# A change to a kernel

A Trainium2 kernel in raw Bass. Each change is traced through the code before it is run; then its result is given, and at the end why.

## The inputs

From the reference program:

~~~python
kernel_name = 'mk_adj_preln_d2_adj_r2_4a2ce2'
_drawn_inputs = setup_inputs
def setup_inputs(seed: int=0):
    np.random.seed(seed)
    _w = jnp.asarray
    def _rec_inputs():
        import jax
        import jax.numpy as jnp
        _gk = jax.random.key(seed)
        x = -0.0005207 + 1.001 * jax.random.normal(jax.random.fold_in(_gk, 1), (4096, 128), jnp.float32)
        _w = (1.0 + jnp.arange(4096, dtype=jnp.float32)) ** (-0.5)
        _w = _w / _w.mean()
        _pij = jnp.clip(0.000488281 * _w[:, None] * _w[None, :], 0.0, 1.0)
        _a = jax.random.uniform(jax.random.fold_in(_gk, 2), (4096, 4096)) < _pij
        adj = _a.astype(jnp.int32)
        return (x, adj)
    x, adj = _rec_inputs()
    def _L0_gnn_setup():
        import jax, jax.numpy as jnp
        import numpy as np
        ALPHA = 0.2
        MASK_VAL = -9000000000000000.0
        key = jax.random.key(seed)
        k1, k2, k3, k4 = jax.random.split(key, 4)
        N, Fin, Fout = (4096, 128, 128)
        h = jax.random.normal(k1, (N, Fin), dtype=jnp.float32)
        adj = jax.random.randint(k2, (N, N), 0, 2, dtype=jnp.int32)
        W = jax.random.normal(k3, (Fin, Fout), dtype=jnp.float32) * 0.06
        a = jax.random.normal(k4, (2 * Fout, 1), dtype=jnp.float32) * 0.06
        return {'h': h, 'adj': adj, 'W': W, 'a': a}
    _L0_gnn_all = _L0_gnn_setup()
    _L0_gnn_in = {k: v for k, v in _L0_gnn_all.items() if k in ('W', 'a')}
    del _L0_gnn_all
    def _L1_gnn_setup():
        import jax, jax.numpy as jnp
        import numpy as np
        ALPHA = 0.2
        NEG_FILL = -9000000000000000.0
        key = jax.random.key(seed)
        k_h, k_adj, k_W, k_a = jax.random.split(key, 4)
        N, D_IN, D_OUT = (4096, 128, 128)
        h = jax.random.normal(k_h, (N, D_IN), dtype=jnp.float32)
        adj = jax.random.randint(k_adj, (N, N), 0, 2, dtype=jnp.int32)
        W = jax.random.normal(k_W, (D_IN, D_OUT), dtype=jnp.float32) * (1.414 * np.sqrt(2.0 / (D_IN + D_OUT)))
        a = jax.random.normal(k_a, (2 * D_OUT, 1), dtype=jnp.float32) * (1.414 * np.sqrt(2.0 / (2 * D_OUT + 1)))
        return {'h': h, 'adj': adj, 'W': W, 'a': a}
    _L1_gnn_all = _L1_gnn_setup()
    _L1_gnn_in = {k: v for k, v in _L1_gnn_all.items() if k in ('W', 'a')}
    del _L1_gnn_all
    return {'x': x, 'adj': adj, 'L0_gnn_W': _L0_gnn_in['W'], 'L0_gnn_a': _L0_gnn_in['a'], 'L1_gnn_W': _L1_gnn_in['W'], 'L1_gnn_a': _L1_gnn_in['a']}
def setup_inputs(seed=0):
    import zlib
    import numpy as np
    out = dict(_drawn_inputs(seed))
    spreads = {}
    factors = {}
    for name, (base, spread) in spreads.items():
        noise = np.random.default_rng([zlib.crc32(name.encode()), seed]).standard_normal(out[name].shape)
        drawn = base * np.exp(spread * noise) if base else spread * noise
        out[name] = jnp.asarray(drawn.astype(out[name].dtype))
    for name, factor in factors.items():
        out[name] = (out[name] * factor).astype(out[name].dtype)
    return out
~~~

## The kernel

This version passes the check below. Parts that the changes do not touch are left out, as marked.

~~~python
from contextlib import ExitStack
import concourse.bass as bass
from concourse import mybir
P = 128
ALPHA = 0.2
MASKED = 9.0e15
EPS = 1e-5
BYTES = 4
GROUP = BYTES * P
BITS = (0x08, 0x10, 0x20, 0x40)
BIT_VALUE = (2.0 ** -6, 2.0 ** -5, 2.0 ** -3, 2.0)
ALL_BITS = 0x78787878
BLOCK_TILES = 4
BLOCK = BLOCK_TILES * P
LOW_SCALE = 2048.0
T_MAX = 6.0
V_BOUND = 10.0
DEN_UNIT = 16.0
TINY = 1e-30
HUGE = 1e30
ALU = mybir.AluOpType
ACT = mybir.ActivationFunctionType
AX = mybir.AxisListType
# ... lines 24 to 27 left out
U32 = mybir.dt.uint32
U8 = mybir.dt.uint8
I8 = mybir.dt.int8
def word(bit):
    return bit * 0x01010101
class Ticks:
    def __init__(self, eng, semaphore, step):
        self.eng, self.semaphore, self.step = eng, semaphore, step
        self.value = eng.alloc_register()
        eng.reg_mov(self.value, step)
    def wait(self, value):
        if isinstance(value, int):
            return self.eng.wait_ge(self.semaphore, value)
        self.eng.wait_ge(self.semaphore, self.value)
        self.eng.reg_add(self.value, self.value, self.step)
def fast_layer(ctx, nc, layer, x_in, adj, w_in, a_in, out, mem, before=None):
    first = layer == 0
    n = adj.shape[0]
    tiles = n // P
    blocks = n // BLOCK
# ... lines 48 to 50 left out
    HALF = n // 2
    W = 2 * (P + 1)
# ... lines 53 to 56 left out
    def sem(name):
        return ctx.enter_context(nc.semaphore(f"layer{layer}_{name}"))
    at = [0]
    def take(w):
        at[0] += w
        return small[:, at[0] - w:at[0]]
    wa = take(2)
    mean_rep = take(P)
# ... lines 65 to 86 left out
    def place(region, width):
        buf, start = regions[region]
        regions[region][1] += width
        return buf[:, start:start + width]
    w_sb = place("early", P)
    a_rep = place("early", 2 * P)
# ... lines 93 to 104 left out
    PAIR = 2 * (P + 1) + 2
    at_v = 4 * BYTES * (P + 1)
    v_sb = [spare2[:, at_v + 2 * r * PAIR:at_v + 2 * (r + 1) * PAIR].rearrange("p (a c) -> p a c", a=2)
            for r in range(2)]
    v_psum = [acc[:, r, :, :] for r in range(2)] if first else [mem["tr_banks"]] * 2
    X_PARTS = 4
    if first:
        LN_PARTS = [range(tiles // X_PARTS), range(tiles // X_PARTS, tiles)]
    else:
        cuts = [0] + [b * BLOCK_TILES for b in (blocks - 3, blocks - 1, blocks)]
        LN_PARTS = [range(*pair) for pair in zip(cuts, cuts[1:])]
    LN_STEPS = 13
    EARLY_GROUPS = 0 if first else 3
    def early_groups(c):
        done = 2 * (c - (blocks - 3)) + 1
        return range(done, min(done + 2, EARLY_GROUPS))
    w2_ready = sem("w2_ready")
    n2_ready = sem("n2_ready")
# ... lines 123 to 143 left out
    ready = sem("ready")
    adj_in = [[sem(f"adj_in_{name}{h}") for h in range(2)] for name in ("pool", "act")]
    packed = [sem("packed_pool"), sem("packed_act")]
    transposed = sem("transposed")
    combined = sem("combined")
# ... lines 149 to 162 left out
    POOL, SCALAR = 0, 1
    POOL_TILE = 2
    ACT_TILES = (0, 1, 3)
    dve_bytes = ((0, 1), (0,)) if first else ((0,), (0,))
    act_bytes = [[byte for byte in range(BYTES) if byte not in mine] for mine in dve_bytes]
    def compared(by, b, g):
        whole, odd = g // 2, g % 2
        per_pair = len(by[0]) + len(by[1])
        return b * (groups // 2 * per_pair) + (whole * per_pair + len(by[0]) + odd * len(by[1]))
    def act_tile(b, k):
        return b * 3 + (ACT_TILES.index(k % BLOCK_TILES) + 3 * (k // BLOCK_TILES))
    def prologue_steps(eng, step):
        with eng.Fori(0, blocks // 2 - 2) as i:
            for r in range(2):
                step(i * 2 + r, i, r)
        for c in range(blocks - 4, blocks):
            step(c, c // 2, c % 2)
    def stages(eng, stage, next_layer):
        stage(-1, 1, first, first, True, False, None)
        stage(0, 0, first, first, True, True, None)
        with eng.Fori(0, blocks // 2 - 2) as i:
            stage(i * 2 + 1, 1, first, first, True, True, None)
            stage(i * 2 + 2, 0, first, first, True, True, None)
        stage(blocks - 3, 1, first, False, True, True, None)
        stage(blocks - 2, 0, False, False, True, True, next_layer)
        stage(blocks - 1, 1, False, False, False, True, next_layer)
    def sync(sp):
        if before:
            sp.wait_ge(before["transposed"], tiles + 2)
        sp.dma_start(w_sb, w_in).then_inc(loaded, 16)
        sp.dma_start(a_rep, a_in.rearrange("c o -> o c").broadcast_to([P, 2 * P])).then_inc(loaded, 16)
        if first:
            for part in range(X_PARTS):
                of_part = slice(part * tiles // X_PARTS, (part + 1) * tiles // X_PARTS)
                sp.dma_start(x_sb[:, of_part, :], x_in.rearrange("(t p) f -> p t f", p=P)[:, of_part, :])\
                    .then_inc(x_loaded[part], 16)
            def load(who, tile, h):
                sp.dma_start(mem["adj_sb"][who][h][:, :], adj[bass.ds(tile * P, P), h * HALF:(h + 1) * HALF])\
                    .then_inc(adj_in[who][h], 16)
            def load_for_act(tile, m):
                for h in range(2):
                    sp.wait_ge(packed[SCALAR], m * 2 + (h - 1))
                    load(SCALAR, tile, h)
            def load_for_pool(tile, m, h):
                sp.wait_ge(packed[POOL], m * 2 + (h - 1))
                load(POOL, tile, h)
            for who, tile in ((SCALAR, 0), (POOL, POOL_TILE)):
                for h in range(2):
                    load(who, tile, h)
            with sp.Fori(0, blocks - 1) as b:
                load_for_act(b * 4 + 1, act_tile(b, 1))
                load_for_pool(b * 4 + (4 + POOL_TILE), b + 1, 0)
                load_for_act(b * 4 + 3, act_tile(b, 3))
                load_for_pool(b * 4 + (4 + POOL_TILE), b + 1, 1)
                load_for_act(b * 4 + 4, act_tile(b, 4))
            load_for_act(tiles - 3, act_tile(blocks - 1, 1))
            load_for_act(tiles - 1, act_tile(blocks - 1, 3))
        else:
            def store(row_tile, count):
                sp.wait_ge(x_done, row_tile + count)
                sp.dma_start(out[bass.ds(row_tile * P, count * P), :].rearrange("(t p) f -> p t f", p=P),
                             x_sb[:, bass.ds(row_tile, count), :]).then_inc(stored, 16)
            with sp.Fori(0, blocks - 1) as b:
                store(b * BLOCK_TILES, BLOCK_TILES)
            for row_tile in range(tiles - BLOCK_TILES, tiles):
                store(row_tile, 1)
            sp.wait_ge(stored, 16 * (blocks - 1 + BLOCK_TILES))
    def gpsimd(pool):
        if first:
            arrived = [Ticks(pool, adj_in[POOL][h], 16) for h in range(2)]
            with pool.Fori(0, blocks) as m:
                pool.wait_ge(transposed, m * 4 + (POOL_TILE - 4 + 3))
                for h in range(2):
                    arrived[h].wait(m * 16 + 16)
                    nc.gpsimd.tensor_scalar(mem["bytes"][POOL][:, h * HALF // 4:(h + 1) * HALF // 4].bitcast(U8),
                                            mem["adj_sb"][POOL][h][:, :], 0, 120.0, ALU.is_le, ALU.mult)\
                        .then_inc(packed[POOL], 1)
    def tensor_program(pe):
        def transpose_h(c, r):
            pe.wait_ge(norm_ready, c + 1)
            for k in range(BLOCK_TILES):
                last = nc.tensor.transpose(pro[:, 0, k * P:(k + 1) * P], norm[r][:, k * P:(k + 1) * P], ident[:, :])
            last.then_inc(h_psum, 1)
        def transpose_adj(tile, who, packed_halves):
            pe.wait_ge(packed[who], packed_halves)
            pe.wait_ge(combined, tile * 4 + 1)
            for w in range(words):
                last = nc.tensor.transpose(tr[:, w, :], mem["bytes"][who][:, w * P:(w + 1) * P], ident[:, :])
            last.then_inc(transposed, 1)
        def project(c, i, r):
            pe.wait_ge(hT_ready, c + 1)
            pe.wait_ge(v_ready, c + (1 if first else 2))
            for b in range(BYTES):
                o = (b % 2) * (P + 1)
                nc.tensor.matmul(v_psum[r][:, b // 2, o:o + P + 1], hT[r][:, b::BYTES], wx, start=True, stop=True)
            for k in range(BLOCK_TILES):
                last = nc.tensor.matmul(v_psum[r][:, k // 2, W + k % 2:W + k % 2 + 1], hT[r][:, k * P:(k + 1) * P],
                                        wa[:, 0:1], start=True, stop=True)
            last.then_inc(projected, 1)
            if not (isinstance(c, int) and c == blocks - 1):
                transpose_h(c + 1, 1 - r)
            if first and not isinstance(c, int):
                if r == 0:
                    transpose_adj(i, SCALAR, i * 2 + 2)
            elif first and c == blocks - 4:
                transpose_adj(POOL_TILE, POOL, 2)
            elif first and c == blocks - 3:
                transpose_adj(3, SCALAR, 6)
            elif first and c == blocks - 1:
                transpose_adj(4, SCALAR, 8)
            pe.wait_ge(s_kept, c + 1)
            nc.tensor.matmul(pro[:, 1, :], wa1_rep, hT[r], start=True, stop=True).then_inc(s_psum, 1)
        def multiply_early(some_groups):
            pe.wait_ge(parts_ready, 2 * some_groups.stop)
            multiply(0, 0, 0, some_groups)
        def prologue():
            pe.wait_ge(w2_ready, 1)
            nc.tensor.matmul(pro[:, 0, 0:P], ones[:, :], squares, start=True, stop=True).then_inc(n2_ready, 1)
            yield
            if first:
                pe.sem_inc(transposed, 2)
            else:
                pe.wait_ge(before["combined"], tiles * 4 + 1)
            transpose_h(0, 0)
            yield
            pe.wait_ge(w2_ready, 7)
            if first:
                prologue_steps(pe, project)
            else:
                for c in range(blocks):
                    project(c, c // 2, c % 2)
                    if c == blocks - 3:
                        pe.wait_ge(before["h_ready"], tiles + 2)
                        multiply_early(range(1))
                    if c > blocks - 3:
                        multiply_early(early_groups(c - 1))
                    yield
            pe.wait_ge(head, 2)
            nc.tensor.matmul(pro[:, 0, 0:P], h_rep, w_sb, start=True, stop=True).then_inc(mean_psum, 1)
        masks_built = Ticks(pe, masks_ready, 1)
        sums_read = Ticks(pe, h_ready, 1)
        def multiply(b, r, k, group_range):
            if 0 in group_range:
                sums_read.wait(b * BLOCK_TILES + (k + 1))
            for g in group_range:
                if k == 0:
                    masks_built.wait(b * groups + (g + 1))
                for byte in range(BYTES):
                    j = BYTES * g + byte
                    for sign in range(2):
                        mask = masks[r][sign][:, g, k * P:(k + 1) * P].bitcast(FP8)\
                            .rearrange("p (i b) -> p b i", b=BYTES)[:, byte, :]
                        last = nc.tensor.matmul(acc[:, k % 2, sign, 0:W], mask, parts[:, j, sign, :],
                                                start=(j == 0), stop=(j == tiles - 1))
            if groups - 1 in group_range:
                last.then_inc(acc_done, 1)
        def transpose_next(b, k, transposing):
            if transposing:
                tile = b * BLOCK_TILES + (2 * BLOCK_TILES + k)
                if k == POOL_TILE:
                    transpose_adj(tile, POOL, b * 2 + 6)
                else:
                    transpose_adj(tile, SCALAR, b * 6 + 2 * (act_tile(2, k) + 1))
        def stage(b, r, transposing, ahead, building, multiplying, next_layer):
            if not multiplying:
                pe.wait_ge(ready, 1)
            for k in range(BLOCK_TILES):
                if next_layer and b == blocks - 2 and k == 2:
                    next(next_layer)
                in_middle = isinstance(b, int) and b == 0 and k == 1
                if multiplying and not in_middle:
                    transpose_next(b, k, transposing)
                if in_middle:
                    multiply(b, r, k, range(groups // 2))
                    transpose_next(b, k, transposing)
                    multiply(b, r, k, range(groups // 2, groups))
                elif not multiplying:
                    if k > 0:
                        transpose_next(b, k, transposing)
                    multiply(0, 0, 0, range(max(2 * k - 1, EARLY_GROUPS),
                                            2 * k + 1 if k < BLOCK_TILES - 1 else groups))
                elif isinstance(b, int) and b == 0 and k == 0:
                    pass
                elif next_layer and b == blocks - 1:
                    multiply(b, r, k, range(groups // 2))
                    if k > 0:
                        next(next_layer)
                    multiply(b, r, k, range(groups // 2, groups))
                    if k < BLOCK_TILES - 1:
                        next(next_layer)
                else:
                    multiply(b, r, k, range(groups))
        def run_stages(next_layer):
            pe.reg_mov(masks_built.value, groups + 1)
            pe.reg_mov(sums_read.value, BLOCK_TILES + 1)
            stages(pe, stage, next_layer)
        return prologue(), run_stages
    def scalar_program(act):
        def weight_norm():
            act.wait_ge(w2_ready, 3)
            nc.scalar.activation(root, n2, ACT.Sqrt).then_inc(root_ready, 1)
        def deviations(part):
            of = slice(LN_PARTS[part].start, LN_PARTS[part].stop)
            act.wait_ge(ln, part * LN_STEPS + 8)
            nc.scalar.activation(std[:, of], var[:, of], ACT.Sqrt).then_inc(std_ready, 1)
        def compare_for(b, r):
            def compare(g):
                below_t = masks[1 - r][1][:, g, :].bitcast(I8).rearrange("p (i b) -> p b i", b=BYTES)
                for byte in act_bytes[g % 2]:
                    j = BYTES * g + byte
                    nc.scalar.activation(below_t[:, byte, :], s_rows[:, bass.ds(b * BLOCK + BLOCK, BLOCK)],
                                         ACT.Sign, bias=t_all[:, j:j + 1]).then_inc(signed, 1)
            return compare
        def pack(m, tile_before, halves=(0, 1)):
            if 0 in halves:
                act.wait_ge(transposed, tile_before + 3)
            for h in halves:
                act.wait_ge(adj_in[SCALAR][h], m * 16 + 16)
                nc.scalar.activation(mem["bytes"][SCALAR][:, h * HALF // 4:(h + 1) * HALF // 4].bitcast(U8),
                                     mem["adj_sb"][SCALAR][h][:, :], ACT.Relu, bias=127.0, scale=-127.0)\
                    .then_inc(packed[SCALAR], 1)
        def relu(c, r):
            act.wait_ge(h_psum, c + 1)
            act.wait_ge(root_ready, 1)
            nc.scalar.activation(hT[r], pro[:, 0, :], ACT.Relu, accum_out=h_sum[:, bass.ds(c, 1)])\
                .then_inc(hT_ready, 1)
        def copy_out(c, i, r):
            act.wait_ge(projected, c + 1)
            nc.scalar.activation(v_sb[r], v_psum[r][:, :, 0:PAIR], ACT.Copy).then_inc(v_ready, 1)
            act.wait_ge(bounded, c + 1)
            for k, slope in enumerate((1.0, ALPHA)):
                nc.scalar.activation(exps[r][:, k, :], t_low[r], ACT.Exp, scale=slope).then_inc(exp_t, 1)
            if not (isinstance(c, int) and c == blocks - 1):
                relu(c + 1, 1 - r)
            if first:
                if not isinstance(c, int):
                    pack(i + 1, i, (r,))
                elif c in (blocks - 3, blocks - 2):
                    pack(3, 3, (c - (blocks - 3),))
                elif c == blocks - 1:
                    pack(4, 4, (0,))
            for k in range(2):
                act.wait_ge(v_scaled, c * 2 + (k + 1))
                act.wait_ge(root_ready, 1)
                nc.scalar.activation(parts[:, bass.ds(c * BYTES, BYTES), k, 0:P + 1], scaled[r][:, k, :, :],
                                     ACT.Copy, scale=1.0 / LOW_SCALE).then_inc(hi_ready, 1)
            act.wait_ge(s_psum, c + 1)
            act.wait_ge(root_ready, 1)
            nc.scalar.activation(s_rows[:, bass.ds(c * BLOCK, BLOCK)], pro[:, 1, :], ACT.Copy).then_inc(s_kept, 1)
        def prologue():
            weight_norm()
            deviations(0)
            act.sem_inc(s_kept, 1)
            act.sem_inc(v_ready, 2)
            yield
            relu(0, 0)
            if first:
                pack(0, -1)
                deviations(1)
            yield
            if first:
                prologue_steps(act, copy_out)
            else:
                act.wait_ge(before["masks_ready"], blocks * groups)
                compare = compare_for(-1, 1)
                for c in range(blocks):
                    if c == 3:
                        deviations(1)
                    if c == blocks - 3:
                        compare(0)
                        deviations(2)
                    copy_out(c, c // 2, c % 2)
                    if c >= blocks - 3:
                        for g in early_groups(c):
                            compare(g)
                    yield
            act.wait_ge(head, 3)
            nc.scalar.activation(w4[:, :, 0], s_neg, ACT.Exp).then_inc(row_exp, 1)
            act.wait_ge(head, 4)
            nc.scalar.activation(w4[:, :, 2], tmp, ACT.Exp).then_inc(row_exp, 1)
        def stage(b, r, transposing, ahead, building, multiplying, next_layer):
            if not multiplying:
                act.wait_ge(ready, 1)
            compare_all = compare_for(b, r)
            def compare(g):
                if building and (EARLY_GROUPS if not multiplying else 0) <= g < groups:
                    compare_all(g)
            def pack_tile(k, halves=(0, 1)):
                tile = b * BLOCK_TILES + (2 * BLOCK_TILES + k)
                pack(b * 3 + act_tile(2, k), tile - (2 if k == 3 else 1), halves)
            compare(0)
            if transposing:
                pack_tile(1, (1,))
            compare(1)
            compare(2)
            for k in range(BLOCK_TILES):
                tile = b * BLOCK_TILES + k
                if multiplying:
                    act.wait_ge(den_steps, tile * 6 + 3)
                    nc.scalar.activation(fill, mean_rep, ACT.Copy, scale=flag).then_inc(fill_ready, 1)
                if ahead and k == 2 and multiplying:
                    pack_tile(BLOCK_TILES)
                if ahead and k == 3:
                    pack_tile(BLOCK_TILES + 1, (0,))
                if transposing and k < 2 and not multiplying:
                    pack_tile(3, (k,))
                compare(2 * k + 3)
                compare(2 * k + 4)
                if transposing and k < 2 and multiplying:
                    pack_tile(3, (k,))
                if ahead and k == 2 and not multiplying:
                    pack_tile(BLOCK_TILES)
                if multiplying:
                    act.wait_ge(h_ready, tile + 3)
                    nc.scalar.activation(e_buf, h_buf, ACT.Relu, scale=-1.0).then_inc(e_neg, 1)
                    act.wait_ge(e_neg, tile + 1)
                    nc.scalar.activation(e_buf, e_buf, ACT.Exp, scale=-1.0).then_inc(e_ready, 1)
                if next_layer and b == blocks - 2 and k == BLOCK_TILES - 1:
                    next(next_layer)
                if next_layer and b == blocks - 1 and k < BLOCK_TILES - 1:
                    for part in range(2):
                        next(next_layer)
                if building or multiplying:
                    act.wait_ge(ready, 1)
        return prologue(), lambda next_layer: stages(act, stage, next_layer)
    def vector_program(dve):
        def square_weights():
            dve.wait_ge(loaded, 32)
            nc.vector.tensor_tensor(squares, w_sb, w_sb, ALU.mult).then_inc(w2_ready, 1)
        def largest_norm():
            dve.wait_ge(n2_ready, 1)
            nc.vector.reduce_max(n2, pro[:, 0, 0:P], AX.X).then_inc(w2_ready, 1)
            dve.wait_ge(w2_ready, 2)
            nc.vector.tensor_scalar(mem["bad"][:, 2 * layer:2 * layer + 1], n2, HUGE, None, ALU.is_le)
            nc.vector.tensor_scalar(n2, n2, TINY, None, ALU.max).then_inc(w2_ready, 1)
        def weights():
            nc.vector.tensor_tensor(products, a_rep.rearrange("p (c f) -> p c f", c=2),
                                    w_sb.unsqueeze(1).broadcast_to([P, 2, P]), ALU.mult).then_inc(w2_ready, 1)
            dve.wait_ge(w2_ready, 4)
            nc.vector.reduce_sum(wa, products, AX.X).then_inc(w2_ready, 1)
# ... lines 503 to 511 left out
        def statistics(row_tiles, part=None):
            for t in row_tiles:
                if first and t % (tiles // X_PARTS) == 0:
                    dve.wait_ge(x_loaded[t * X_PARTS // tiles], 16)
                if before:
                    dve.wait_ge(before["x_done"], t + 1)
                last = nc.vector.bn_stats(stats[:, t, :], x_sb[:, t, :])
            if part is not None:
                last.then_inc(ln, 1)
        def layer_norm(part, meanwhile=None):
# ... lines 522 to 534 left out
            nc.vector.tensor_scalar(var_, var_, 1.0 / P, EPS, ALU.mult, ALU.add).then_inc(ln, 1)
            if meanwhile is not None:
                meanwhile()
            dve.wait_ge(std_ready, part + 1)
# ... lines 539 to 548 left out
        def mask_steps(b, r):
            nxt = b * groups + groups
            rows = bass.ds(b * BLOCK + BLOCK, BLOCK)
            def compare(g):
                below_t = masks[1 - r][1][:, g, :].bitcast(U8).rearrange("p (i b) -> p b i", b=BYTES)
                for byte in dve_bytes[g % 2]:
                    j = BYTES * g + byte
                    nc.vector.tensor_scalar(below_t[:, byte, :], s_rows[:, rows], neg_t[:, j:j + 1],
                                            float(BITS[g % 4]), ALU.is_lt, ALU.mult).then_inc(below, 1)
            def cut_neg(g):
                neg = masks[1 - r][1][:, g, :]
                dve.wait_ge(below, compared(dve_bytes, b + 1, g))
                dve.wait_ge(signed, compared(act_bytes, b + 1, g))
                nc.vector.scalar_tensor_tensor(neg, neg, word(BITS[g % 4]), bits[:, g // 4, rows],
                                               ALU.bitwise_and, ALU.bitwise_and).then_inc(neg_ready, 1)
            def cut_pos(g):
                dve.wait_ge(neg_ready, nxt + (g + 1))
                nc.vector.scalar_tensor_tensor(masks[1 - r][0][:, g, :], bits[:, g // 4, rows],
                                               word(BITS[g % 4]), masks[1 - r][1][:, g, :],
                                               ALU.bitwise_and, ALU.bitwise_xor).then_inc(masks_ready, 1)
            return compare, cut_neg, cut_pos
        def normalise(c, r):
            for k in range(BLOCK_TILES):
                t = c * BLOCK_TILES + k
                last = nc.vector.tensor_scalar(norm[r][:, k * P:(k + 1) * P],
                                               x_sb[:, bass.ds(t, 1), :].rearrange("p t f -> p (t f)"),
                                               mean[:, bass.ds(t, 1)], rstd[:, bass.ds(t, 1)],
                                               ALU.subtract, ALU.mult)
            last.then_inc(norm_ready, 1)
        def combine(tile, step):
            where = bits[:, :, bass.ds(tile * P, P)]
            came = tr[:, step::4, :].bitcast(U32)
            if step == 0:
                dve.wait_ge(transposed, tile + 3)
                nc.vector.tensor_scalar(where, came, word(BITS[0]), ALL_BITS, ALU.bitwise_and, ALU.bitwise_xor)\
                    .then_inc(combined, 1)
            else:
                dve.wait_ge(combined, tile * 4 + (step + 1))
                nc.vector.scalar_tensor_tensor(where, came, word(BITS[step]), where, ALU.bitwise_and,
                                               ALU.bitwise_xor).then_inc(combined, 1)
        def split(c, i, r):
# ... lines 590 to 596 left out
            nc.vector.tensor_copy(t_all[:, bass.ds(j, BYTES)].rearrange("p (a b) -> p a b", a=2), t_of)
            if not isinstance(c, int) or c < (blocks - 2 if first else blocks - 3):
                normalise(c + 2, r)
            dve.wait_ge(exp_t, c * 2 + 2)
# ... lines 601 to 605 left out
            for k in range(2):
                nc.vector.tensor_tensor(scaled[r][:, k, :, 0:P].rearrange("p (a b) f -> p a b f", a=2), v_of,
                                        exps[r][:, k, :].rearrange("p (a b) -> p a b", a=2).unsqueeze(3)
                                        .broadcast_to([P, 2, 2, P]), ALU.mult).then_inc(v_scaled, 1)
            tile = i if not isinstance(c, int) else {blocks - 4: POOL_TILE, blocks - 3: 3, blocks - 1: 4}.get(c)
            if first and (r == 0 if not isinstance(c, int) else tile is not None):
                for step in range(4):
                    combine(tile, step)
# ... lines 614 to 620 left out
        def prologue():
            dve.sem_inc(h_ready, 2)
            if first:
                square_weights()
                largest_norm()
                weights()
                dve.sem_inc(combined, 1)
                statistics(LN_PARTS[0], 0)
                layer_norm(0)
                for c in range(2):
                    normalise(c, c)
                statistics(LN_PARTS[1], 1)
                layer_norm(1)
                prologue_steps(dve, split)
            else:
                square_weights()
                statistics(range(0, 10))
                yield
                statistics(range(10, LN_PARTS[0].stop), 0)
                yield
                largest_norm()
                yield
                layer_norm(0)
                yield
                dve.wait_ge(before["acc_done"], (blocks - 1) * BLOCK_TILES)
                for c in range(2):
                    normalise(c, c)
                weights()
                yield
                compare, cut_neg, cut_pos = mask_steps(-1, 1)
                def build(*some_groups):
                    for g in some_groups:
                        compare(g)
                        cut_neg(g)
                        cut_pos(g)
                for c in range(blocks):
                    if c == 3:
                        statistics(LN_PARTS[1], 1)
                        layer_norm(1)
                    if c == blocks - 3:
                        statistics(LN_PARTS[2], 2)
                        layer_norm(2, lambda: build(0))
                        normalise(blocks - 1, 1)
                    split(c, c // 2, c % 2)
                    if c >= blocks - 3:
                        build(*early_groups(c))
                    yield
            finish_prologue()
        def finish_prologue():
# ... lines 670 to 673 left out
            dve.wait_ge(parts_ready, 2 * blocks)
            if not EARLY_GROUPS:
                nc.vector.tensor_scalar(neg_t, t_all, -1.0, None, ALU.mult)
            nc.vector.tensor_scalar(s_neg, s_col, 1.0 - ALPHA, 0.0, ALU.mult, ALU.min).then_inc(head, 1)
            nc.vector.tensor_scalar(tmp, s_col, ALPHA - 1.0, 0.0, ALU.mult, ALU.min).then_inc(head, 1)
            nc.vector.scalar_tensor_tensor(mean, t_all, -1.0, t_all, ALU.mult, ALU.max).then_inc(head, 1)
            dve.wait_ge(head, 5)
            nc.vector.tensor_scalar(mean, mean, T_MAX, None, ALU.is_le).then_inc(head, 1)
            dve.wait_ge(head, 6)
            nc.vector.tensor_reduce(mem["bad"][:, 2 * layer + 1:2 * layer + 2], mean, axis=AX.X, op=ALU.min)\
# ... lines 684 to 690 left out
            nc.vector.tensor_scalar(w4k, w4, k_v, None, ALU.mult).then_inc(ready, 1)
        def stage(b, r, transposing, ahead, building, multiplying, next_layer):
            compare, cut_neg, cut_pos = mask_steps(b, r)
            def row(k):
                return b * BLOCK_TILES + k
            def weigh_sums(k):
                dve.wait_ge(acc_done, row(k) + 1)
                w_t = w4[:, bass.ds(row(k), 1), :].rearrange("p t (a b) -> p (t a) b", a=2)
                nc.vector.tensor_tensor(den4.rearrange("p (a b) -> p a b", a=2), acc[:, k % 2, :, P:W:P + 1], w_t,
                                        ALU.mult).then_inc(den_steps, 1)
            def add_sums(k):
                dve.wait_ge(den_steps, row(k) * 6 + 1)
                nc.vector.reduce_sum(den, den4, AX.X).then_inc(den_steps, 1)
            def guard(k):
                dve.wait_ge(den_steps, row(k) * 6 + 2)
                nc.vector.tensor_scalar(flag, den, 0.0, None, ALU.is_equal).then_inc(den_steps, 1)
                nc.vector.tensor_scalar(den, den, TINY, None, ALU.max).then_inc(den_steps, 1)
            def invert(k):
                dve.wait_ge(den_steps, row(k) * 6 + 4)
                nc.vector.reciprocal(rec, den).then_inc(den_steps, 1)
            def row_factors(k):
                wk_t = w4k[:, bass.ds(row(k), 1), :].rearrange("p t k -> p (t k)")
                dve.wait_ge(den_steps, row(k) * 6 + 5)
                nc.vector.tensor_scalar(w4r, wk_t, rec, None, ALU.mult).then_inc(den_steps, 1)
            def average(k, m):
                o = (m % 2) * (P + 1)
                if m == 0:
                    dve.wait_ge(den_steps, row(k) * 6 + 6)
                    dve.wait_ge(fill_ready, row(k) + 1)
                else:
                    dve.wait_ge(h_steps, row(k) * 3 + m)
                nc.vector.scalar_tensor_tensor(h_buf, acc[:, k % 2, m // 2, o:o + P], w4r[:, m:m + 1],
                                               h_buf if m else fill, ALU.mult, ALU.add)\
                    .then_inc(h_steps if m < 3 else h_ready, 1)
            def elu(k):
                dve.wait_ge(e_ready, row(k) + 1)
                nc.vector.scalar_tensor_tensor(e_buf, e_buf, -1.0, h_buf, ALU.add, ALU.max).then_inc(up_ready, 1)
            def update(k):
                x_t = x_sb[:, bass.ds(row(k), 1), :].rearrange("p t f -> p (t f)")
                dve.wait_ge(up_ready, row(k) + 1)
                nc.vector.tensor_tensor(x_t, x_t, e_buf, ALU.add).then_inc(x_done, 1)
            def build(g, *steps):
                if building and (EARLY_GROUPS if not multiplying else 0) <= g < groups:
                    for step in steps:
                        step(g)
            def combine_tile(k, step):
                if transposing if k < BLOCK_TILES else ahead:
                    combine(b * BLOCK_TILES + (2 * BLOCK_TILES + k), step)
            unfinished = multiplying and not (isinstance(b, int) and b == 0)
            build(0, compare)
            if unfinished:
# ... lines 742 to 745 left out
            build(0, cut_pos)
            if next_layer and b == blocks - 1:
                next(next_layer)
            for k in range(BLOCK_TILES):
                g = 2 * k + 1
                if multiplying:
                    weigh_sums(k)
                build(g, compare)
                if multiplying:
                    add_sums(k)
                    if k:
                        elu(k - 1)
                    guard(k)
                    if k:
                        update(k - 1)
                    invert(k)
                build(g, cut_neg)
                if multiplying:
                    row_factors(k)
                late = not multiplying
                if not late:
                    combine_tile(k + 1, 0)
                for m in range(4):
                    if multiplying:
                        average(k, m)
                    if m < 3 and not late:
                        combine_tile(k + 1, m + 1)
                build(g, cut_pos)
                build(g + 1, compare, cut_neg, cut_pos)
                if late:
                    for step in range(4):
                        combine_tile(k + 1, step)
                if next_layer:
                    for part in range(1 if b == blocks - 2 or k == 0 else 2 if k < BLOCK_TILES - 1 else 0):
                        next(next_layer)
            if isinstance(b, int) and b == blocks - 1:
                elu(BLOCK_TILES - 1)
                update(BLOCK_TILES - 1)
        return prologue(), lambda next_layer: stages(dve, stage, next_layer)
    return {"sync": sync, "gpsimd": gpsimd, "tensor": tensor_program, "scalar": scalar_program, "vector": vector_program,
            "transposed": transposed, "combined": combined, "acc_done": acc_done, "masks_ready": masks_ready,
            "x_done": x_done, "h_ready": h_ready}
def fast_path(nc, x_in, adj, weights, out, mems):
    with ExitStack() as ctx:
        one = fast_layer(ctx, nc, 0, x_in, adj, *weights[0], out, mems[0])
        two = fast_layer(ctx, nc, 1, x_in, adj, *weights[1], out, mems[1], one)
        def both(name, eng):
            prologue, run_stages = one[name](eng)
            next_layer, run_next_stages = two[name](eng)
            for _ in prologue:
                pass
            run_stages(next_layer)
            for _ in next_layer:
                pass
            run_next_stages(None)
        with nc.Block() as block:
            @block.sync
            def _(sp):
                one["sync"](sp)
                two["sync"](sp)
            @block.gpsimd
            def _(pool):
                one["gpsimd"](pool)
            @block.tensor
            def _(pe):
                both("tensor", pe)
            @block.scalar
            def _(act):
                both("scalar", act)
            @block.vector
            def _(dve):
                both("vector", dve)
def general_layer(nc, layer, x_in, adj, w_in, a_in, out, x_sb, ident, room, psum):
    n = adj.shape[0]
    tiles = n // P
    with ExitStack() as ctx:
        def sem(name):
            return ctx.enter_context(nc.semaphore(f"general{layer}_{name}"))
        at = [0, 0]
        def take(words, part=1):
            at[part] += words
            return room[part][:, at[part] - words:at[part]]
        adj_tile = take(n, 0).bitcast(I32)
        score = take(n, 0)
        prob = take(n, 0)
        t_rows = take(n, 0)
        v_all = take(n, 0).rearrange("p (t f) -> p t f", f=P)
        probT = take(n, 0).rearrange("p (t i) -> p t i", i=P)
        w_ext = take(P + 2)
        a_rep = take(2 * P)
        products = take(2 * P)
        wa2_rep = take(P)
        s_all = take(tiles)
        norm_tile = take(P)
        hT = take(P)
        norm = score.rearrange("p (t f) -> p t f", f=P)
        squares = prob.rearrange("p (t f) -> p t f", f=P)
        out_tile = take(P)
        pos = take(P)
        neg = take(P)
        mean = take(tiles)
        var = take(tiles)
# ... lines 848 to 854 left out
        _, psH, psV, psT, psP, psO = psum[0], psum[1], psum[2], psum[3], psum[4:6], psum[6]
# ... lines 856 to 873 left out
        SC_STEPS, EP_STEPS = 8, 6
        groups = tiles // 4
        with nc.Block() as block:
            @block.gpsimd
            def _(pool):
                if layer == 0:
                    pool.dma_start(x_sb[:, :, :], x_in.rearrange("(t p) f -> p t f", p=P)).then_inc(loaded, 16)
                pool.dma_start(w_ext[:, 0:P], w_in).then_inc(loaded, 16)
                pool.dma_start(a_rep, a_in.rearrange("c o -> o c").broadcast_to([P, 2 * P])).then_inc(loaded, 16)
            @block.sync
            def _(sp):
                with sp.Fori(0, tiles) as i:
                    sp.wait_ge(sc, i * SC_STEPS + 1)
                    sp.dma_start(adj_tile, adj[bass.ts(i, P), :]).then_inc(adj_loaded, 16)
                if layer == 1:
                    sp.wait_ge(ep, tiles * EP_STEPS + 1)
                    sp.dma_start(out.rearrange("(t p) f -> p t f", p=P), x_sb[:, :, :]).then_inc(stored, 16)
                    sp.wait_ge(stored, 16)
            @block.tensor
            def _(pe):
                pe.wait_ge(loaded, 48 if layer == 0 else 32)
                pe.wait_ge(wa_steps, 4)
                with pe.Fori(0, tiles) as i:
                    pe.wait_ge(norm_ready, i + 1)
                    nc.tensor.transpose(psH[:, 0:P], norm_tile, ident[:, :]).then_inc(h_transposed, 1)
                    pe.wait_ge(hT_ready, i + 1)
                    nc.tensor.matmul(psV[:, 0:P + 2], hT, w_ext, start=True, stop=True)
                    nc.tensor.matmul(psT[:, 0:P], wa2_rep, hT, start=True, stop=True).then_inc(projected, 1)
                pe.sem_inc(product, 1)
                with pe.Fori(0, tiles) as i:
                    pe.wait_ge(exp_done, i + 1)
                    for g in range(groups):
                        if g < 2:
                            pe.wait_ge(probT_ready, i * groups + 1)
                        else:
                            pe.wait_ge(probT_ready, i * groups + g)
                        for k in range(4):
                            j = 4 * g + k
                            last = nc.tensor.transpose(psP[g % 2][:, k * P:(k + 1) * P],
                                                       prob[:, j * P:(j + 1) * P], ident[:, :])
                        last.then_inc(p_transposed, 1)
                    pe.wait_ge(probT_ready, i * groups + (groups + 1))
                    pe.wait_ge(ep, i * EP_STEPS + 1)
                    for j in range(tiles):
                        last = nc.tensor.matmul(psO[:, 0:P], probT[:, j, :], v_all[:, j, :],
                                                start=(j == 0), stop=(j == tiles - 1))
                    last.then_inc(product, 1)
            @block.scalar
            def _(act):
                act.wait_ge(ln, 6)
                nc.scalar.activation(std, var, ACT.Sqrt).then_inc(std_ready, 1)
                with act.Fori(0, tiles) as i:
                    act.wait_ge(h_transposed, i + 1)
                    nc.scalar.activation(hT, psH[:, 0:P], ACT.Relu).then_inc(hT_ready, 1)
                act.sem_inc(probT_ready, 1)
                with act.Fori(0, tiles) as i:
                    act.wait_ge(sc, i * SC_STEPS + (SC_STEPS + 1))
                    nc.scalar.activation(prob, score, ACT.Exp, bias=neg_max, accum_out=row_sum).then_inc(exp_done, 1)
                    act.wait_ge(product, i + 1)
                    for g in range(groups):
                        act.wait_ge(p_transposed, i * groups + (g + 1))
                        nc.scalar.activation(probT[:, 4 * g:4 * g + 4, :], psP[g % 2][:, 0:4 * P].rearrange("p (t i) -> p t i", i=P),
                                             ACT.Copy).then_inc(probT_ready, 1)
                    act.wait_ge(ep, i * EP_STEPS + 4)
                    nc.scalar.activation(neg, neg, ACT.Exp).then_inc(elu_exp, 1)
            @block.vector
            def _(dve):
                def run(count, base, signal, ops):
                    for k, op in enumerate(ops):
                        op().then_inc(signal, 1)
                        dve.wait_ge(signal, base + (count + k + 1))
# ... lines 945 to 961 left out
                run(6, 0, ln, [
# ... lines 963 to 967 left out
                    lambda: nc.vector.tensor_tensor(norm, norm, per_row(rstd), ALU.mult)])
                with dve.Fori(0, tiles) as i:
                    nc.vector.tensor_copy(norm_tile, score[:, bass.ts(i, P)]).then_inc(norm_ready, 1)
                    dve.wait_ge(projected, i + 1)
# ... lines 972 to 976 left out
                dve.sem_inc(ep, 1)
                with dve.Fori(0, tiles) as i:
                    base = i * SC_STEPS + 1
                    dve.wait_ge(adj_loaded, i * 16 + 16)
# ... lines 981 to 1004 left out
def build(nc, x, adj, w0, a0, w1, a1, out):
    n = adj.shape[0]
    tiles = n // P
    with ExitStack() as ctx:
        def sb(name, shape, dtype):
            return ctx.enter_context(nc.sbuf_tensor(name, shape, dtype))
        def sem(name):
            return ctx.enter_context(nc.semaphore(name))
        mem = {
            "x_sb": sb("x_sb", [P, tiles, P], F32),
            "s_rows": sb("s_rows", [P, n], F32),
            "bits": sb("bits", [P, 2, n], U32),
            "parts": sb("parts", [P, tiles, 2, 2 * (P + 1)], F16),
            "ident": sb("ident", [P, P], F32),
# ... lines 1019 to 1028 left out
        half = n // 2
        mem["adj_sb"] = [[room[:, 4 * n + (2 * r + h) * half:4 * n + (2 * r + h + 1) * half].bitcast(I32)
                          for h in range(2)] for r in range(2)]
        byte_room = room[:, 4 * n + 4 * half:]
        mem["bytes"] = [byte_room[:, r * n // 4:(r + 1) * n // 4] for r in range(2)]
        parts_words = tiles * 2 * (P + 1)
        after_parts = room[:, 4 * n + parts_words:]
# ... lines 1036 to 1043 left out
        psum = ctx.enter_context(nc.psum_tensor("psum", [P, 8, 512], F32))
# ... lines 1045 to 1050 left out
        zeroed, made = sem("zeroed"), sem("made")
        with nc.Block() as block:
            @block.gpsimd
            def _(pool):
                nc.gpsimd.memset(mem["ones"][:, :], 1.0).then_inc(made, 1)
                nc.gpsimd.memset(mem["ident"][:, :], 0.0).then_inc(zeroed, 1)
                pool.wait_ge(zeroed, 1)
                nc.gpsimd.affine_select(out=mem["ident"][:, :], in_=mem["ident"][:, :], compare_op=ALU.not_equal, fill=1.0,
                                        base=0, pattern=[[-1, P]], channel_multiplier=1).then_inc(made, 1)
                pool.wait_ge(made, 2)
        fast_path(nc, x, adj, ((w0, a0), (w1, a1)), out, (mem, mem1))
        checks, counted, judged = sem("checks"), sem("counted"), sem("judged")
        with nc.Block() as block:
            @block.vector
            def _(dve):
                nc.vector.tensor_reduce(verdict[:, 0:1], mem["bad"][:, :], axis=AX.X, op=ALU.min).then_inc(checks, 1)
                dve.wait_ge(checks, 1)
                nc.vector.tensor_scalar(verdict[:, 1:2], verdict[:, 0:1], -1.0, 1.0, ALU.mult, ALU.add).then_inc(checks, 1)
                dve.wait_ge(counted, 1)
                nc.vector.tensor_copy(verdict_int[:, :], psum[0:1, 6, 0:1]).then_inc(judged, 1)
                dve.wait_ge(judged, 1)
            @block.tensor
            def _(pe):
                pe.wait_ge(checks, 2)
                nc.tensor.matmul(psum[0:1, 6, 0:1], verdict[:, 1:2], mem["ones"][:, 0:1], start=True, stop=True)\
                    .then_inc(counted, 1)
        failed = nc.values_load(verdict_int[0:1, 0:1], min_val=0, max_val=P)
# ... lines 1078 to 1082 left out
INPUTS = ["x", "adj", "L0_gnn_W", "L0_gnn_a", "L1_gnn_W", "L1_gnn_a"]
def kernel(**inputs):
# ... lines 1085 to 1089 left out
    for name in INPUTS:
        arrays[f"in_{name}"] = np.ascontiguousarray(inputs[name])
        a = arrays[f"in_{name}"]
        args.append(nc.dram_tensor(f"in_{name}", a.shape, mybir.dt.from_np(a.dtype), kind="ExternalInput").ap())
    shape = inputs["x"].shape
    args.append(nc.dram_tensor("out_x", shape, F32, kind="ExternalOutput").ap())
# ... lines 1096 to 1099 left out
~~~

## The check

Each version is built for the chip and then run in the instruction-level simulator with its race detector on. The run must end, and the outputs must be finite and agree with the reference within bounds. A version can fail by a data race, a semaphore race, a deadlock, NaN or inf, wrong values, a read of memory that it has not written, or a refusal by the build. The simulator fills memory that was never written with NaN and refuses most reads of bytes that still belong to an earlier tile. The race detector takes semaphore waits and drains, with what follows from them, as order. Queue order serves between TensorE's matmuls and transposes, except in the row-tile case below; on another engine it does not order a compute instruction's write after an earlier compute instruction's read, whatever the distance. It also counts as data races, when nothing orders them, two engines on one PSUM bank and 32-partition quadrant, reads included; two matmuls from different row tiles of one tiling mode into one bank and quadrant; and two Pool instructions in which different Q7 cores both read or both write the same 16 partitions, the cores being counted from each operand's start partition. A wait on an engine's compute instruction covers its earlier compute instructions. Most reads of SBUF or PSUM bytes last written under another tensor's name are refused, padding included.

## Change 1, to the kernel above

~~~diff
--- before.py
+++ after.py
@@ -227,16 +227,6 @@
             for row_tile in range(tiles - BLOCK_TILES, tiles):
                 store(row_tile, 1)
             sp.wait_ge(stored, 16 * (blocks - 1 + BLOCK_TILES))
-    def gpsimd(pool):
-        if first:
-            arrived = [Ticks(pool, adj_in[POOL][h], 16) for h in range(2)]
-            with pool.Fori(0, blocks) as m:
-                pool.wait_ge(transposed, m * 4 + (POOL_TILE - 4 + 3))
-                for h in range(2):
-                    arrived[h].wait(m * 16 + 16)
-                    nc.gpsimd.tensor_scalar(mem["bytes"][POOL][:, h * HALF // 4:(h + 1) * HALF // 4].bitcast(U8),
-                                            mem["adj_sb"][POOL][h][:, :], 0, 120.0, ALU.is_le, ALU.mult)\
-                        .then_inc(packed[POOL], 1)
     def tensor_program(pe):
         def transpose_h(c, r):
             pe.wait_ge(norm_ready, c + 1)
@@ -381,6 +371,13 @@
                 nc.scalar.activation(mem["bytes"][SCALAR][:, h * HALF // 4:(h + 1) * HALF // 4].bitcast(U8),
                                      mem["adj_sb"][SCALAR][h][:, :], ACT.Relu, bias=127.0, scale=-127.0)\
                     .then_inc(packed[SCALAR], 1)
+        def pack_third(m, h, tile_before):
+            if tile_before is not None:
+                act.wait_ge(transposed, tile_before + 3)
+            act.wait_ge(adj_in[POOL][h], m * 16 + 16)
+            nc.scalar.activation(mem["bytes"][POOL][:, h * HALF // 4:(h + 1) * HALF // 4].bitcast(U8),
+                                 mem["adj_sb"][POOL][h][:, :], ACT.Relu, bias=127.0, scale=-127.0)\
+                .then_inc(packed[POOL], 1)
         def relu(c, r):
             act.wait_ge(h_psum, c + 1)
             act.wait_ge(root_ready, 1)
@@ -419,6 +416,8 @@
             if first:
                 pack(0, -1)
                 deviations(1)
+                for h in range(2):
+                    pack_third(0, h, None)
             yield
             if first:
                 prologue_steps(act, copy_out)
@@ -460,6 +459,8 @@
                 if multiplying:
                     act.wait_ge(den_steps, tile * 6 + 3)
                     nc.scalar.activation(fill, mean_rep, ACT.Copy, scale=flag).then_inc(fill_ready, 1)
+                if transposing and k < 2:
+                    pack_third(b + 2, k, b * BLOCK_TILES + (BLOCK_TILES + POOL_TILE))
                 if ahead and k == 2 and multiplying:
                     pack_tile(BLOCK_TILES)
                 if ahead and k == 3:
@@ -782,7 +783,7 @@
                 elu(BLOCK_TILES - 1)
                 update(BLOCK_TILES - 1)
         return prologue(), lambda next_layer: stages(dve, stage, next_layer)
-    return {"sync": sync, "gpsimd": gpsimd, "tensor": tensor_program, "scalar": scalar_program, "vector": vector_program,
+    return {"sync": sync, "tensor": tensor_program, "scalar": scalar_program, "vector": vector_program,
             "transposed": transposed, "combined": combined, "acc_done": acc_done, "masks_ready": masks_ready,
             "x_done": x_done, "h_ready": h_ready}
 def fast_path(nc, x_in, adj, weights, out, mems):
@@ -803,9 +804,6 @@
             def _(sp):
                 one["sync"](sp)
                 two["sync"](sp)
-            @block.gpsimd
-            def _(pool):
-                one["gpsimd"](pool)
             @block.tensor
             def _(pe):
                 both("tensor", pe)
~~~

### Trace

1. Hunks in order.
 - Hunk 1 deletes `gpsimd(pool)`. It waited on `transposed` and `adj_in[POOL][h]`, wrote `mem["bytes"][POOL]` and incremented `packed[POOL]`.
 - Hunk 2 adds `pack_third(m, h, tile_before)` on ScalarE, with the same buffers and semaphores.
 - Hunk 3 adds `pack_third(0, h, None)` for both halves in the first layer's ScalarE prologue.
 - Hunk 4 adds `pack_third(b + 2, k, ...)` in ScalarE's `stage` for `transposing and k < 2`.
 - Hunks 5 and 6 drop the dictionary key and the Pool block. Sizes are n=4096, tiles=32, blocks=8.

2. Waits that left with the Pool loop: `transposed >= 4m+1` and `adj_in[POOL][h] >= 16m+16`. `transposed` starts at 2 through `pe.sem_inc(transposed, 2)`, so tile t finished means t+3. The value 4m+1 therefore means tile 4m-2, the previous third tile. The new wait is `tile_before + 3` with `tile_before = 4b+6`. With m=b+2 that is 4m-2, the same tile. For m=0 no wait is given, but `pack(0, -1)` just before waits `transposed >= 2` on the same queue, which is more than the old 1.

3. Is every third tile packed exactly once? `transposing` is `first` for stages -1, 0, the loop's 1 to 4, and 5, and False for 6 and 7. So m = b+2 covers 1 to 7, plus 0 in the prologue: eight tiles, 16 increments. PE asks `packed[POOL] >= b*2+6` for tile 4b+10. At b=-1 that is 4 for tile 6 (m=1); at b=2 it is 10 for tile 18 (m=4); at b=5 it is 16 for tile 30 (m=7). The prologue asks 2 for tile 2. In layer 1 `transposing` is False and the prologue calls are under `if first`, so nothing extra runs there.

4. Are the values right? Pool wrote 120 (0x78) for adj <= 0; ScalarE writes Relu(127-127*adj), 0x7F or 0. `combine` takes `came` ANDed with `word(BITS[step])`, bits 0x08 to 0x40, all set in 0x7F. The extra low bits never reach `bits`. The inputs come from a boolean cast, so adj is 0 or 1. As fp32 words for the transpose, 0x7F7F7F7F has exponent 254, hence finite, and any mixture of 0 and 0x7F bytes has a top half of at most 0x7F7F. No NaN or inf pattern arises, and the same patterns already serve the other three tiles in each block.

5. Operand legality: int32 SBUF input, u8 SBUF output, immediate bias and scale. This has exactly the form of `pack`. The Trainium skill's ScalarE page gives `func(scale * in + bias)`, and no PSUM operand is involved.

6. Could the prologue hang? ScalarE runs `relu(0, 0)`, `pack(0,-1)`, `deviations(1)`, then both thirds. `adj_in[POOL][h] >= 16` comes from loads sync issues up front, before its loop. Sync iteration 0 then goes: tile 1 (needs tile 0 packed), third m=1 h0 (needs `packed[POOL] >= 1`), tile 3, third m=1 h1 (needs 2), tile 4. Both values are reached before `prologue_steps`, where c=0 needs only tile 1 and c=2 needs tile 3. At c=7, `pack(4, 4, (0,))` needs tile 5, whose load stands first in iteration 1, ahead of any wait for `packed[POOL] >= 3`. No cycle here.

7. Stage -1. The start packs tile 5 h1, already loadable. At k=0, `pack_third(1, 0, 2)` waits `transposed >= 5` (tile 2, PE prologue at c=4) and `adj_in >= 32`, issued in iteration 0. That brings `packed[POOL]` to 3, so sync passes third m=2 h0 and loads tile 7 h0; only after this does ScalarE reach `pack_tile(3, (0,))`. The order matters and is right. At k=1 the third's h1 makes 4, which frees third m=2 h1, and tile 8, packed at k=2, follows in sync's order.

8. Middle stage b=2. Start: tile 17 h1. Sync iteration 4 begins with tile 17, behind iteration 3's thirds m=4 h0 and h1, which need `packed[POOL]` 7 and 8 (m=3). Stage 1 supplied these at k=0 and k=1. At stage 2, k=0, `pack_third(4, 0, 14)` waits for `transposed >= 17`: PE does tile 14 in stage 1 at k=2. Its increment to 9 frees iteration 4's m=5 h0 and then tile 19 h0, which `pack_tile(3, (0,))` asks for later in the same k. At k=1 the increment to 10 frees m=5 h1, then tile 20, needed at k=2. Tile 21 h0 is first in iteration 5, needed at k=3.

9. Is there a cross-engine cycle in that stage? PE at k=2 needs `packed[POOL] >= 10` for tile 18. ScalarE gives it at k=1, after waiting for `den_steps` of row 9, which needs `acc_done` from PE's multiply at k=1, earlier on PE's queue. Before that, ScalarE's k=0 waits `h_ready`, for which VectorE must combine tile 17; PE transposes tile 17 at k=1 before that multiply, and its bytes were packed at the stage's start. VectorE's `average(1, 0)` needs `fill_ready`, and the fill is issued before `pack_third`. The graph stays acyclic. In stage 0 the k=0 multiply is skipped because stage -1 did it, and k=1 splits around `transpose_next`; neither needs a third of a later tile.

10. Last trip, b=5: `pack_third(7, k, 26)` needs tile 26 transposed (stage 4, k=2) and `adj_in >= 128`. Iteration 6 loaded m=7 after `packed[POOL]` 13 and 14, given in stage 4. Tile 29 follows that iteration on sync; stage 4 at k=3 packs its h0, and stage 5 its h1 and tile 31. Eight loads per half match 128.

11. Is there a data race on `bytes[POOL]`? Both halves wait on PE's completion of the previous third before overwriting, since k=0 and k=1 each pass `tile_before`. PE reads after `packed[POOL]`. On `adj_sb[POOL][h]`, the next DMA waits `m*2 + (h-1)`, which counts through half h of m-1; the increment sits on the ACTIVATE, so it signals completion. Each `adj_in` semaphore has one DMA in flight. `packed[POOL]` now has one incrementing engine, ScalarE, in h0, h1 order, so counts are unambiguous.

12. Layer handover: sync for layer 1 waits `before["transposed"] >= 34`, tile 31 done, and PE's earlier tile 30 waited on 16 packs. Reuse of that room keeps its order. The ready name `gpsimd` is no longer called; a `Block` without Pool already appears in the final verdict block.

13. Left-out lines (region layout, parts of `split` and `stage`) are not altered. The added register expressions have the form of those in `pack`. Riskiest access: the stage's overwrite of `bytes[POOL]`, closed by `act.wait_ge(transposed, tile_before + 3)`; the hang risk closes because each third precedes `pack_tile(3, (k,))`. The forecast is a pass.

Verdict before the run: it passes the check (chance of passing: 90 in 100).

### Result

The version passed the check. It also gave the right result on a Trainium2 chip.

## Why change 1 passed

A near version deadlocked:

~~~text
DeadlockException: Deadlock detected!
simulate(): machine quiescent with 10 timeline(s) still parked — deadlock:
  Core 0: ACT waits for SP, SP waits for ACT.
  The program has branches, so an instruction said to be still to come may never run.
  Core 0: ACT is stuck at I-4158 (Activation, kernel.py:371): layer0_adj_in_act0 (Sem131) is 32 and must be >= 48. SP I-108 (DMACopy, kernel.py:200) adds 16 on each pass of its loop, and SP is stuck in that loop at I-10267; 4 more instructions would add to it.
[cut]
~~~

From that version to this one:

~~~diff
--- before.py
+++ after.py
@@ -385,7 +385,4 @@
                 .then_inc(hT_ready, 1)
         def copy_out(c, i, r):
-            if first and isinstance(c, int) and c == blocks - 4:
-                for h in range(2):
-                    pack_third(0, h, None)
             act.wait_ge(projected, c + 1)
             nc.scalar.activation(v_sb[r], v_psum[r][:, :, 0:PAIR], ACT.Copy).then_inc(v_ready, 1)
@@ -420,4 +417,6 @@
                 pack(0, -1)
                 deviations(1)
+                for h in range(2):
+                    pack_third(0, h, None)
             yield
             if first:
~~~

The place most easily broken is the first layer's ScalarE prologue, because `sync` is one in-order program feeding both buffers. In its iteration 0, after tile 1, `load_for_pool` waits `packed[POOL]` for `m * 2 + (h - 1)` = 1 with m=1, h=0. Only then does it load tile 3 for ScalarE.

Pool formerly supplied that count on a separate engine. Now ScalarE must supply it before it first needs tile 3. That need comes at c=2, where `pack(i + 1, i, (r,))` with i=1, r=0 waits `adj_in[SCALAR][0]` for 2*16+16 = 48. The added `for h in range(2): pack_third(0, h, None)`, placed before `prologue_steps`, raises `packed[POOL]` to 2, which frees both thirds of iteration 0.

The near version ran the same two calls at `c == blocks - 4`, that is c=4, after c=2. Its message fits: `layer0_adj_in_act0` is 32, holding the loads of tiles 0 and 1 only, and must reach 48. By the code, SP is parked on `packed[POOL]` >= 1, the only unmet wait ahead of the load of tile 3; the cut message names the cycle ACT–SP but not that wait. The deciding rule comes from the code: an engine must not wait for a load queued behind a count it increments later itself. This version also gave the right result on the chip.

The trace in hindsight. Step 6 decided it: it listed sync's iteration 0 in order and noted that both `packed[POOL]` values are reached before `prologue_steps`, where c=2 needs tile 3. That is the very dependency the near version broke. Steps 7, 8 and 10 close the same risk inside `stage`; their values recount correctly: `packed[POOL]` 3 and 4, 9 and 10, 13 and 14, and tile_before 2, 14 and 26. Step 13 names the stage's overwrite as riskiest and closes the hang risk through the order before `pack_tile(3, (k,))`; the near run shows the prologue placement was equally tight. The result settles the open doubt over left-out `split` and `stage` lines for this run.

To carry over. When work moves from its own engine onto one that also consumes loads from a shared in-order DMA issuer, list the issuer's waits in order and check that the engine gives each count before it first waits for any load queued behind it, in the prologue as well as in the loop.
